# A change to a kernel

A Trainium2 kernel in Tile for eight cores. Each change is traced through the code before it is run; then its result is given, and at the end why.

## The inputs

From the reference program:

~~~python
kernel_name = 'mk_seq_postln_d1_jaxref_r8_38d937'
~~~

The reference program's inputs, by name, type and shape, before any split over the cores:

~~~text
L0_attn_u: bfloat16 [4, 1024, 128]
L0_attn_W_in: bfloat16 [256, 128]
L0_attn_log_lambda: bfloat16 [256]
L0_attn_W_out: bfloat16 [128, 256]
L0_attn_D: bfloat16 [128]
L0_ffn_ln1_w: bfloat16 [128]
L0_ffn_ln2_w: bfloat16 [128]
L0_ffn_Wq: bfloat16 [128, 128]
L0_ffn_bq: bfloat16 [128]
L0_ffn_Wk: bfloat16 [128, 32]
L0_ffn_bk: bfloat16 [32]
L0_ffn_Wv: bfloat16 [128, 32]
L0_ffn_bv: bfloat16 [32]
L0_ffn_qn_w: bfloat16 [8]
L0_ffn_kn_w: bfloat16 [8]
L0_ffn_Wg: bfloat16 [8, 8]
L0_ffn_bg: bfloat16 [8]
L0_ffn_Wo: bfloat16 [128, 128]
L0_ffn_bo: bfloat16 [128]
L0_ffn_Wr: bfloat16 [128, 8]
L0_ffn_br: bfloat16 [8]
L0_ffn_W1: bfloat16 [8, 128, 512]
L0_ffn_b1: bfloat16 [8, 512]
L0_ffn_W2: bfloat16 [8, 256, 128]
L0_ffn_b2: bfloat16 [8, 128]
~~~

## The kernel

This version passes the check below.

~~~python
import numpy as np
import ml_dtypes
import concourse.bass as bass
from concourse import mybir
BF = mybir.dt.bfloat16
F32 = mybir.dt.float32
I32 = mybir.dt.int32
ACTF = mybir.ActivationFunctionType
ALU = mybir.AluOpType
P = 128
NEG = -1.0e30
FILL = 368
LIM = 60.0
LIM_BITS = int(np.float32((LIM / 8.0 ** 0.5) ** 0.5).view(np.int32))
def input_shard_spec():
    return {"L0_attn_u": (("core_a", "core_b"), None, None)}
def _tables():
    inv_freq = 1.0 / 10000.0 ** (np.arange(0, 8, 2, dtype=np.float64) / 8.0)
    rope = np.zeros((2, P, 4, 2, 3, 8), np.float32)
    p = np.arange(P)
    for par in range(2):
        for c in range(4):
            toks = [256 * c + 2 * p + par]
            for b in range(2):
                toks.append(128 * (2 * c + b) + 2 * (p % 64) + np.where(p < 64, par, 1 - par))
            for h in range(3):
                f = toks[h][:, None] * inv_freq[None, :]
                rope[par, :, c, 0, h, :] = np.concatenate([np.cos(f), np.cos(f)], 1)
                rope[par, :, c, 1, h, :] = np.concatenate([-np.sin(f), np.sin(f)], 1)
    causal = np.zeros((2, P, P), np.float32)
    for par in range(2):
        keys = 2 * (p % 64) + np.where(p < 64, par, 1 - par)
        causal[par] = np.where(keys[None, :] <= 2 * (p[:, None] % 64) + par, 0.0, NEG)
    bdmask = (p[:, None] // 8 == p[None, :] // 8).astype(np.float32)
    rep = (np.arange(8)[:, None] == p[None, :] % 8).astype(np.float32)
    keep = np.where(causal[:, 0:64] == 0.0, 3.0e38, 0.0).transpose(0, 2, 1)
    return rope, causal, keep, bdmask, rep
def kernel(tc, ins, outs):
    nc = tc.nc
    bf = ml_dtypes.bfloat16
    rope_np, causal_np, keep_np, bd_np, rep_np = _tables()
    rk_np = np.concatenate([rope_np.reshape(2, P, 192), causal_np, keep_np], 2)
    rope_d = nc.inline_tensor(rk_np.astype(bf), "rope_c")
    bd_d = nc.inline_tensor(bd_np.astype(bf), "bd_c")
    rep_d = nc.inline_tensor(rep_np.astype(bf), "rep_c")
    u, W_in, ll, W_out, D = (ins["L0_attn_" + n] for n in ("u", "W_in", "log_lambda", "W_out", "D"))
    (ln1_w, ln2_w, Wq, bq, Wk, bk, Wv, bv, qn_w, kn_w, Wg, bg, Wo, bo, Wr, br, W1, b1, W2, b2) = (
        ins["L0_ffn_" + n]
        for n in "ln1_w ln2_w Wq bq Wk bk Wv bv qn_w kn_w Wg bg Wo bo Wr br W1 b1 W2 b2".split()
    )
    out = outs[0]
    E_ = mybir.EngineType
    V, S, G, T = nc.vector, nc.scalar, nc.gpsimd, nc.tensor
    def col(ap):
        return ap[:].unsqueeze(1)
    def row(ap, n=P):
        return ap[:].partition_broadcast(n)
    with (
        tc.sbuf_pool(name="const", bufs=1) as cp,
        tc.sbuf_pool(name="work", bufs=2) as wp,
        tc.sbuf_pool(name="pt", bufs=4) as pp,
        tc.psum_pool(name="ps_s", bufs=2) as ps_s,
        tc.psum_pool(name="ps_a", bufs=1) as ps_a,
        tc.psum_pool(name="ps_m", bufs=3) as ps_m,
    ):
        def mm(o, l, r, start=True, stop=True, **k):
            return T.matmul(o, l, r, start=start, stop=stop, skip_group_check=True, **k)
        def psm(shape, dt=F32):
            return ps_m.tile(shape, dt, name="psm", tag="psm")
        def ct(shape, dt, name):
            return cp.tile(shape, dt, name=name)
        u_nat = ct([P, 8, P], BF, "u_nat")
        uv = u[0].rearrange("(b p) d -> p b d", p=P)
        win_nat = ct([P, 2, P], BF, "win_nat")
        wout_nat = ct([P, P, 2], BF, "wout_nat")
        llt = ct([P, 2], BF, "llt")
        Dt = ct([P, 1], BF, "Dt")
        l1 = ct([P, 2], BF, "l1")
        wqkv_n = ct([P, 192], BF, "wqkv_n")
        bqkv = ct([P, 192], BF, "bqkv")
        wqk = ct([P, 2, 8], BF, "wqk")
        rk = ct([P, 384], BF, "rk")
        sm8 = ct([8, 12], BF, "sm8")
        eyeb = ct([P, P], BF, "eyeb")
        eye = ct([P, P], F32, "eye")
        onec = ct([P, 1], BF, "onec")
        epsc = ct([P, 3], F32, "epsc")
        qpd = ct([P, 4, 4, 128], BF, "qpd")
        kpd = ct([P, 8, 128], BF, "kpd")
        vaug = ct([P, 8, 4, 9], BF, "vaug")
        lam = ct([P, 2], F32, "lam")
        oml = ct([P, 2], F32, "oml")
        el = ct([P, 2], F32, "el")
        winT = ct([P, 256], BF, "winT")
        uT = ct([P, 4, 2, 64, 2], BF, "uT")
        xs = [ct([P, 4, 2, 64, 2], BF, f"xs{h}") for h in range(2)]
        KT = ct([P, 8, 4, P], BF, "KT")
        Q4 = ct([P, 4, 4, P], BF, "Q4")
        x1b = ct([P, 4, P], F32, "x1b")
        x1s = ct([P, 4, P], F32, "x1s")
        rope = ct([P, 4, 2, 24, 8], BF, "rope")
        w8 = ct([P, 8], F32, "w8")
        woc = ct([P, 2, P], BF, "woc")
        wot = ct([P, 2, P], F32, "wot")
        wom = ct([P, 2], F32, "wom")
        Df = ct([P, 2], F32, "Df")
        dc = ct([P, P], BF, "dc")
        l1f = ct([P, 2], F32, "l1f")
        wqkv = ct([P, 192], BF, "wqkv")
        rep = ct([8, P], BF, "rep")
        bdm = ct([P, P], BF, "bdm")
        bo_b = ct([P, P], BF, "bo_b")
        wo_n = ct([P, P], BF, "wo_n")
        wr_n = ct([P, 8], BF, "wr_n")
        br_b = ct([P, 8], BF, "br_b")
        w1 = ct([P, 8, 512], BF, "w1")
        w2 = ct([P, 8, 2, P], BF, "w2")
        b1p = ct([16, 512], BF, "b1p")
        b2p = ct([16, P], BF, "b2p")
        wmax = ct([1, 1], F32, "wmax")
        run = ct([P, 9], F32, "run")
        tri = ct([P, 2, P], F32, "tri")
        smax = ct([P, 4, 16], F32, "smax")
        wz = ct([P, 512], BF, "wz")
        wgr = ct([8, 16, 8], BF, "wgr")
        wgbd = ct([P, P], BF, "wgbd")
        bgn = ct([P, 1], F32, "bgn")
        wrf = ct([P, 8], F32, "wrf")
        gather = [ct([P, 8, P], BF, f"gather{c}") for c in range(4)]
        mine = [ct([P, P], BF, f"mine{c}") for c in range(4)]
        rkv = rk[:, 0:192].rearrange("p (c t h d) -> p c t h d", c=4, t=2, h=3)
        kpv = kpd[:].rearrange("p b (g r) -> p b g r", g=4)
        qpv = qpd[:].rearrange("p c j (g r) -> p c (j g) r", g=4)
        spar = nc.gpsimd.partition_id() % 2
        tpar = nc.tensor.partition_id() % 2
        tpar = nc.tensor.snap(tpar)
        toth = nc.tensor.snap(1 - tpar)
        def half(t, c, sel):
            return t[:, c, :, :, bass.ds(sel, 1)]
        def loads():
            D_ = nc.sync.dma_start
            D_(out=u_nat[:, 0:2, :], in_=uv[:, 0:2, :])
            nc.scalar.dma_start(out=wqk[:, 1, :], in_=row(kn_w))
            D_(out=wqk[:, 0, :], in_=row(qn_w))
            nc.scalar.dma_start(out=llt[:], in_=ll[:].rearrange("(p h) -> p h", h=2))
            D_(out=win_nat[:], in_=W_in[:, :].rearrange("(p h) d -> p h d", h=2))
            S.preload_act_table_set("natural_log_exp_and_others")
            D_(out=wout_nat[:], in_=W_out[:, :].rearrange("d (p h) -> d p h", h=2))
            nc.gpsimd.dma_start(
                out=rk[:], in_=rope_d[bass.ds(spar, 1), :, :].rearrange("o p a -> (o p) a"),
            )
            G.memset(qpd[:, 2:4], 0.0)
            D_(out=Dt[:], in_=col(D))
            D_(out=u_nat[:, 2:4, :], in_=uv[:, 2:4, :])
            D_(out=wqkv_n[:, 0:128], in_=Wq[:, :])
            D_(out=wqkv_n[:, 128:160], in_=Wk[:, :])
            D_(out=wqkv_n[:, 160:192], in_=Wv[:, :])
            D_(out=l1[:, 0:1], in_=col(ln1_w))
            D_(out=u_nat[:, 4:6, :], in_=uv[:, 4:6, :])
            D_(out=bqkv[:, 0:128], in_=row(bq))
            D_(out=bqkv[:, 128:160], in_=row(bk))
            D_(out=bqkv[:, 160:192], in_=row(bv))
            D_(out=u_nat[:, 6:8, :], in_=uv[:, 6:8, :])
            D_(out=sm8[:, 2:3], in_=col(bg))
            D_(out=sm8[:, 3:11], in_=Wg[:, :])
            D_(out=rep[:], in_=rep_d[:, :])
            D_(out=bdm[:], in_=bd_d[:, :])
            D_(out=l1[:, 1:2], in_=col(ln2_w))
            D_(out=bo_b[:], in_=row(bo))
            D_(out=wo_n[:], in_=Wo[:, :])
            D_(out=wr_n[:], in_=Wr[:, :])
            D_(out=br_b[:], in_=row(br))
            D_(out=w1[:], in_=W1[:, :, :].rearrange("e d f -> d e f"))
            D_(out=w2[:], in_=W2[:, :, :].rearrange("e (h f) d -> f e h d", h=2))
            D_(out=b1p[0:8, :], in_=b1[:, :])
            D_(out=b2p[8:16, :], in_=b2[:, :])
        def expand_rope(c):
            for t in range(2):
                wr_ = wp.tile([P, 1, 8], F32, name="wr_")
                G.tensor_tensor(wr_[:, 0, :], rkv[:, c, t, 0, :], w8[:], ALU.mult)
                G.tensor_copy(rope[:, c, t, 0:16, :], wr_[:].to_broadcast([P, 16, 8]))
            for t in range(2):
                G.tensor_copy(
                    rope[:, c, t, 16:24, :].rearrange("p (b g) d -> p b g d", b=2),
                    rkv[:, c, t, 1:3, :].unsqueeze(2).to_broadcast([P, 2, 4, 8]),
                )
        heads = {}
        def head_in(c):
            pt = psm([P, 1024], BF)
            for b in range(2):
                T.transpose(pt[:, 128 * b : 128 * b + 128], u_nat[:, 2 * c + b, :], eyeb[:])
            S.activation(uT[:, c].rearrange("p a b c -> p (a b c)"), pt[:, 0:256], ACTF.Copy)
        def head_proj(c):
            heads[c] = up = ps_s.tile([P, 2, 256], F32, name="hd", tag="sps")
            for h in range(2):
                mm(up[:, h, :], winT[:, 128 * h : 128 * h + 128], uT[:, c].rearrange("p a b c -> p (a b c)"))
        def head_out(c):
            up = cp.tile([P, 2, 256], F32, name=f"up{c}")
            S.activation(up[:], heads[c][:], ACTF.Copy)
            heads[c] = up
        def scan(c, h):
            up = heads[c]
            init = 0.0 if c == 0 else xs[h][:, c - 1, 1, 63, 1:2]
            V.tensor_tensor_scan(
                xs[h][:, c].rearrange("p a b c -> p (a b c)"),
                lam[:, h : h + 1].to_broadcast([P, 256]),
                up[:, h, :], init, ALU.mult, ALU.add,
            )
        def prep(c, lite=False):
            yield 0
            zc = psm([P, 512])
            zcv = zc[:, 0:256].rearrange("p (b s i) -> p b s i", b=2, s=2)
            sels = ((0, tpar), (1, toth))
            for s_, sel in sels:
                mm(zcv[:, :, s_, :], dc[:], half(uT, c, sel), start=(s_ == 0), stop=False)
                mm(zcv[:, :, s_, :], eyeb[:], half(uT, c, sel), start=False, stop=False)
            for h in range(2):
                for s_, sel in sels:
                    mm(zcv[:, :, s_, :], woc[:, h, :], half(xs[h], c, sel), start=False, stop=(h == 1))
            yield 1
            z32 = wp.tile([P, 2, 2, 64], F32, name="z32")
            zv = z32[:].rearrange("p a b c -> p (a b c)")
            if c < 2:
                S.activation(zv, zc[:, 0:256], ACTF.Copy)
            else:
                V.tensor_copy(zv, zc[:, 0:256])
            yield 0
            zof = wp.tile([P, 2, 64], F32, name="zof")
            zcb = wp.tile([P, 3, 2, 64], BF, name="zcb")
            zcv2 = zcb[:].rearrange("p k b i -> p k (b i)")
            zsq = wp.tile([P, 3, 2, 64], BF, name="zsq")
            zsv = zsq[:].rearrange("p k b i -> p k (b i)")
            V.tensor_copy(zcb[:, 0:2].rearrange("p k b i -> p (k b i)"), zv)
            if c < 2:
                S.activation(zsq[:, 0:2].rearrange("p k b i -> p (k b i)"), zv, ACTF.Square)
            else:
                V.tensor_tensor(zsq[:, 0:2].rearrange("p k b i -> p (k b i)"), zv, zv, ALU.mult)
            V.tensor_copy(zcb[:, 2], zcb[:, 0:2, 0, :])
            V.tensor_copy(zsq[:, 2], zsq[:, 0:2, 0, :])
            G.tensor_copy(zof[:], z32[:, :, 0, :])
            yield 1
            qk = zc
            st = zc[:, 256:259]
            zo = zc[:, 260:388]
            for b in range(2):
                mm(st[:, b : b + 1], zsv[:, b], onec[:])
            for b in range(2):
                o = qk[:, 128:256].rearrange("p (t b n) -> p b t n", t=2, b=2)[:, b]
                mm(o, zcv2[:, b], wqkv[:, 128:192].rearrange("p (t n) -> p t n", t=2))
            mm(qk[:, 0:128], zcv2[:, 2], wqkv[:, 0:128])
            mm(st[:, 2:3], zsv[:, 2], onec[:])
            if c >= 2 and not lite:
                T.transpose(zo, zof[:].rearrange("p b i -> p (b i)"), eye[:])
            yield 1
            vv = wp.tile([P, 4], F32, name="vv")
            S.activation(vv[:, 0:3], st, ACTF.Ln, scale=1.0 + 1e-6, bias=epsc[:, 0:1])
            av = wp.tile([P, 4], F32, name="av")
            S.activation(av[:, 0:3], vv[:, 0:3], ACTF.Exp, scale=-0.5)
            S.activation(vv[:, 3:4], st[:, 2:3], ACTF.Ln, bias=epsc[:, 1:2])
            S.activation(av[:, 3:4], vv[:, 3:4], ACTF.Exp, scale=-0.5)
            yield 1
            yield 2
            X = wp.tile([P, 192], BF, name="X")
            V.scalar_tensor_tensor(X[:, 0:128], qk[:, 0:128], av[:, 2:3], bqkv[:, 0:128], ALU.mult, ALU.add)
            for b in range(2):
                V.scalar_tensor_tensor(
                    X[:, 128 + 32 * b : 160 + 32 * b], qk[:, 128 + 32 * b : 160 + 32 * b], av[:, b : b + 1],
                    bqkv[:, 128:160], ALU.mult, ALU.add,
                )
            sq = wp.tile([P, 192], BF, name="sq")
            V.tensor_tensor(sq[:], X[:], X[:], ALU.mult)
            t1 = wp.tile([P, 192], BF, name="t1")
            V.tensor_tensor(t1[:], X[:], rope[:, c, 0].rearrange("p h d -> p (h d)"), ALU.mult)
            ss = wp.tile([P, 24], F32, name="ss")
            V.tensor_reduce(ss[:], sq[:].rearrange("p (h d) -> p h d", d=8), mybir.AxisListType.X, ALU.add)
            for b in range(2):
                V.scalar_tensor_tensor(
                    vaug[:, 2 * c + b, :, 0:8],
                    qk[:, 192 + 32 * b : 224 + 32 * b].rearrange("p (g d) -> p g d", d=8), av[:, b : b + 1],
                    bqkv[:, 160:192].rearrange("p (g d) -> p g d", d=8), ALU.mult, ALU.add,
                )
            yield 1
            if c < 2 and not lite:
                T.transpose(zo, zof[:].rearrange("p b i -> p (b i)"), eye[:])
            t2 = wp.tile([P, 192], BF, name="t2")
            t2v = t2[:].rearrange("p (h a d) -> p h a d", a=2, d=4)
            Xv = X[:].rearrange("p (h a d) -> p h a d", a=2, d=4)
            rv = rope[:, c, 1].rearrange("p h (a d) -> p h a d", a=2)
            for a in range(2):
                V.tensor_tensor(t2v[:, :, a, :], Xv[:, :, 1 - a, :], rv[:, :, a, :], ALU.mult)
            V.tensor_tensor(t1[:], t1[:], t2[:], ALU.add)
            yield 1
            yield 2
            S.activation(ss[:], ss[:], ACTF.Ln, scale=1.0 / 8, bias=epsc[:, 2:3])
            rr = wp.tile([P, 24], F32, name="rr")
            S.activation(rr[:], ss[:], ACTF.Exp, scale=-0.5)
            yield 1
            yield 2
            V.tensor_tensor(
                kpv[:, 2 * c : 2 * c + 2, :, 0:8],
                t1[:, 128:192].rearrange("p (b g d) -> p b g d", b=2, d=8),
                rr[:, 16:24].rearrange("p (b g) -> p b g", b=2).unsqueeze(3).to_broadcast([P, 2, 4, 8]),
                ALU.mult,
            )
            V.tensor_tensor(
                qpd[:, c].rearrange("p j (g r) -> p j g r", g=4)[:, :, :, 0:8],
                t1[:, 0:128].rearrange("p (g j d) -> p j g d", j=4, d=8),
                rr[:, 0:16].rearrange("p (g j) -> p j g", j=4).unsqueeze(3).to_broadcast([P, 4, 4, 8]),
                ALU.mult,
            )
            if c and not lite:
                V.tensor_scalar(x1s[:, c, :], zo, av[:, 3:4], None, ALU.mult)
            yield 1
            tk = psm([P, 1024], BF)
            if c == 0:
                tq = ps_s.tile([P, 2, 512], F32, name="tq", tag="sps")[:, 0, :].bitcast(BF)
            elif c == 1:
                tq = psm([P, 1024], BF)
            else:
                tq = tk[:, 256:768]
            for b in range(2):
                T.transpose(tk[:, 128 * b : 128 * b + 128], kpd[:, 2 * c + b, :], eyeb[:])
            for j in range(4):
                T.transpose(tq[:, 128 * j : 128 * j + 128], qpd[:, c, j, :], eyeb[:])
            yield 1
            def keys(g):
                r = slice(32 * g, 32 * g + 32)
                o, i = KT[r, 2 * c : 2 * c + 2, g, :], tk[r, 0:256].rearrange("p (b k) -> p b k", b=2)
                if c == 0 and g < 2:
                    S.activation(o, i, ACTF.Copy)
                else:
                    V.tensor_copy(o, i)
            keys(0)
            keys(1)
            if c == 1:
                S.activation(Q4[:, c].rearrange("p j q -> p (j q)"), tq[:, 0:512], ACTF.Copy)
            else:
                V.tensor_copy(Q4[:, c].rearrange("p j q -> p (j q)"), tq[:, 0:512])
            keys(2)
            keys(3)
            if c == 0 and not lite:
                V.tensor_scalar(x1s[:, c, :], zo, av[:, 3:4], None, ALU.mult)
            yield 1
        units = [(c, kb, gp) for c in range(4) for kb in range(2 * c + 2) for gp in range(2)]
        accs, prs, Os, spss = {}, {}, {}, {}
        busy = []
        def late(i):
            c, kb, gp = units[i]
            return kb >= 2 * c and (0 < c < 3)
        def score(i):
            c, kb, gp = units[i]
            q0 = 64 if kb == 2 * c + 1 else 0
            sps = spss[i] = ps_s.tile([P, 2, 4, P], F32, name="sps", tag="sps")
            for gi in range(2):
                mm(sps[:, gi, :, q0:128], KT[:, kb, 2 * gp + gi, :], Q4[:, c, :, q0:128], stop=kb < 2 * c or late(i))
                if kb >= 2 * c and not late(i):
                    mm(sps[:, gi, :, q0 : q0 + 64], rk[:, 192:320],
                       eyeb[:, 0:64].unsqueeze(1).to_broadcast([P, 4, 64]), start=False)
        def score_bound():
            V.tensor_reduce(wmax[:], wqk[0:1].rearrange("p a b -> p (a b)"), mybir.AxisListType.X, ALU.max,
                            apply_absolute_value=True)
        def big_scores():
            v = nc.values_load(wmax[:].bitcast(I32), engines=[E_.PE, E_.Activation, E_.DVE, E_.Pool])
            return v > LIM_BITS
        def row_max(c):
            for j in range(4):
                for b in range(c + 1):
                    t = ps_s.tile([P, 2, 4, P], F32, name="smx", tag="sps")
                    for k in range(2):
                        mm(t[:, k], Q4[:, c, j, :], KT[:, 2 * b + k, :, :])
                    if b == c:
                        V.tensor_tensor(t[:], t[:], tri[:].unsqueeze(2).to_broadcast([P, 2, 4, P]), ALU.add)
                    V.tensor_reduce(
                        smax[:, b, 4 * j : 4 * j + 4], t[:].rearrange("p b g k -> p g b k"), mybir.AxisListType.XY, ALU.max,
                    )
            V.tensor_reduce(
                qpv[:, c, :, 8], smax[:, 0 : c + 1, :].rearrange("p b h -> p h b"), mybir.AxisListType.X, ALU.max, negate=True,
            )
        def expo(i):
            c, kb, gp = units[i]
            q0 = 64 if kb == 2 * c + 1 else 0
            sps = spss.pop(i)
            pr = prs[i] = pp.tile([P, 2, 4, P], BF, name="pr")
            S.activation(
                pr[:].rearrange("p a j q -> p (a j) q")[:, :, q0:128],
                sps[:].rearrange("p a j q -> p (a j) q")[:, :, q0:128],
                ACTF.Exp,
            )
            if late(i):
                dq = pr[:].rearrange("p a j q -> p (a j) q")[:, :, q0 : q0 + 64]
                G.tensor_tensor(dq.bitcast(mybir.dt.int16), dq.bitcast(mybir.dt.int16),
                                rk[:, 320:384].bitcast(mybir.dt.int16).unsqueeze(1).to_broadcast([P, 8, 64]), ALU.min)
        def fill(c, k=1):
            for _ in range(k):
                mm(accs[c][:, 144 : 144 + FILL], eyeb[:], wz[:, 0:FILL], start=False, stop=False)
        def weigh(i):
            c, kb, gp = units[i]
            q0 = 64 if kb == 2 * c + 1 else 0
            pr = prs.pop(i)
            if c not in accs:
                accs[c] = ps_a.tile([P, 512], F32, name="acc", tag="acc")
            acc = accs[c][:, 0:144].rearrange("p (h d) -> p h d", d=9)
            last = kb == 2 * c + 1
            for gi in range(2):
                g = 2 * gp + gi
                for j in range(4):
                    mm(
                        acc[q0:128, 4 * g + j, :], pr[:, gi, j, q0:128], vaug[:, kb, g, :],
                        start=(kb == 0 and g == 0 and j == 0), stop=last,
                    )
            if busy:
                busy.clear()
            elif not (last and (gp == 1 or c == 3)):
                fill(c)
            if last and gp == 1:
                rden = wp.tile([P, 16], F32, name="rden")
                V.reciprocal(rden[:], acc[:, :, 8])
                O = Os[c] = wp.tile([P, 16, 8], BF, name="O")
                V.tensor_tensor(O[:], acc[:, :, 0:8], rden[:].unsqueeze(2).to_broadcast([P, 16, 8]), ALU.mult)
        def post(c):
            O = Os.pop(c)
            tail = c == 3
            def idle(k):
                if tail:
                    fill(3, k)
            pa = psm([P, 512])
            oT_ = pa[:, 0:64].bitcast(BF)
            T.transpose(oT_, O[:].rearrange("p h d -> p (h d)"), eyeb[:])
            G.tensor_tensor(x1b[:, c, :], x1s[:, c, :], bo_b[:], ALU.add)
            yield 1
            OT = wp.tile([P, P], BF, name="OT")
            V.tensor_copy(OT[:], oT_)
            yield 1
            gp_ = pa[:, 128:256]
            mm(gp_, wgbd[:], OT[:])
            xT = ps_s.tile([P, 512], F32, name="xT", tag="sps")[:, 0:128] if tail else pa[:, 0:128]
            if tail:
                mm(xT, x1b[:, c, :], eye[:], start=True, stop=False)
            idle(5)
            yield 1
            tg = wp.tile([P, P], F32, name="tg")
            S.activation(tg[:], gp_, ACTF.Exp, bias=bgn[:], scale=-1.0)
            yield 0 if tail else 1
            S.activation(tg[:], tg[:], ACTF.Ln, bias=1.0)
            yield 0
            S.activation(tg[:], tg[:], ACTF.Exp, scale=-1.0)
            yield 1
            if tail:
                yield 2
            og = wp.tile([P, P], BF, name="og")
            V.tensor_tensor(og[:], tg[:], OT[:], ALU.mult)
            yield 1
            if not tail:
                mm(xT, x1b[:, c, :], eye[:], start=True, stop=False)
            mm(xT, wo_n[:], og[:], start=False, stop=True)
            ao = pa[:, 256:384]
            mm(ao, og[:], wo_n[:])
            idle(2)
            yield 1
            xTf = wp.tile([P, P], F32, name="xTf")
            S.activation(xTf[:], xT, ACTF.Copy)
            x2 = wp.tile([P, P], F32, name="x2")
            V.tensor_tensor(x2[:], ao, x1b[:, c, :], ALU.add)
            junk = wp.tile([P, P], F32, name="junk")
            ms = wp.tile([P, 1], F32, name="ms")
            V.tensor_tensor_reduce(
                out=junk[:], in0=x2[:], in1=x2[:], op0=ALU.mult, op1=ALU.add, scale=1.0 / P, scalar=1e-6,
                accum_out=ms[:],
            )
            yield 1
            yield 2
            xTb = wp.tile([P, P], BF, name="xTb")
            V.tensor_scalar(xTb[:], xTf[:], l1f[:, 1:2], None, ALU.mult)
            lg = pa[:, 384:392]
            mm(lg, xTf[:], wrf[:])
            idle(5)
            r2 = wp.tile([P, 1], F32, name="r2")
            lm = wp.tile([P, 1], F32, name="lm")
            s2 = wp.tile([P, 1], F32, name="s2")
            S.activation(lm[:], ms[:], ACTF.Ln)
            S.activation(r2[:], lm[:], ACTF.Exp, scale=-0.5)
            S.activation(s2[:], lm[:], ACTF.Exp, scale=0.5)
            x12 = wp.tile([P, P], F32, name="x12")
            G.tensor_tensor(x12[:], x1s[:, c, :], x2[:], ALU.add)
            yield 1
            yield 2
            lgs = wp.tile([P, 8], F32, name="lgs")
            V.scalar_tensor_tensor(lgs[:], lg, r2[:], br_b[:], ALU.mult, ALU.add)
            V.tensor_tensor_scan(run[:, 1:9], lgs[:], lgs[:], run[:, 0:1], ALU.max, ALU.max)
            top = wp.tile([P, 2, 9], F32, name="top")
            V.tensor_scalar(top[:, 1, :], run[:], run[:, 8:9], r2[:], ALU.is_ge, ALU.mult)
            V.tensor_scalar(top[:, 0, :], run[:], run[:, 8:9], None, ALU.is_ge)
            oh = wp.tile([P, 16], BF, name="oh")
            V.tensor_tensor(oh[:].rearrange("p (a e) -> p a e", a=2), top[:, :, 1:9], top[:, :, 0:8], ALU.subtract)
            yield 1
            mk = wp.tile([P, 8, P], BF, name="mk")
            hm = wp.tile([P, 8, P], BF, name="hm")
            mb = [None, None]
            def mask(i):
                t = ps_s.tile([P, 2, 4, P], F32, name="mbs", tag="sps")[:, 0] if tail else psm([P, 4, P])[:]
                mb[i] = t
                for e in range(4):
                    k = 8 + 4 * i + e
                    mm(mb[i][:, e, :], oh[:, k : k + 1].to_broadcast([P, P]), eyeb[:])
            def mask_out(i):
                if i == 0 or tail:
                    S.activation(mk[:, 4 * i : 4 * i + 4, :], mb[i], ACTF.Copy)
                else:
                    V.tensor_copy(mk[:, 4 * i : 4 * i + 4, :], mb[i])
            def mask_in(i):
                for e in ((0, 2), (2, 4)) if tail and i == 0 else ((0, 4),):
                    r = slice(4 * i + e[0], 4 * i + e[1])
                    V.tensor_tensor(
                        hm[:, r, :], mb[i][:, e[0] : e[1], :] if tail else mk[:, r, :],
                        xTb[:].unsqueeze(1).to_broadcast([P, e[1] - e[0], P]), ALU.mult,
                    )
            yield 2
            yield 2
            mask(0)
            oT = pa[:, 400:464].bitcast(BF)
            if tail:
                mask(1)
            T.transpose(oT[0:16, :], oh[:], eyeb[:])
            ohT = wp.tile([16, P], BF, name="ohT")
            if tail:
                yield 0
                mask_in(0)
                mask_in(1)
                mask_out(0)
                mask_out(1)
                V.tensor_copy(ohT[:], oT[0:16, :])
            else:
                yield 1
                mask_out(0)
                V.tensor_copy(ohT[:], oT[0:16, :])
                yield 1
                mask(1)
                yield 1
                mask_in(0)
                mask_out(1)
                mask_in(1)
            yield 1
            uu = psm([P, 4, P])
            def up_(e):
                busy.append(0)
                for f in range(4):
                    mm(uu[:, f, :], w1[:, e, 128 * f : 128 * f + 128], hm[:, e, :],
                       start=(e == 0 and f == 0), stop=False)
            for e in range(8):
                up_(e)
                if e < 7:
                    yield 1
            for f in (2, 3, 0, 1):
                mm(uu[:, f, :], b1p[:, 128 * f : 128 * f + 128], ohT[:], start=False, stop=True)
            yy = pa[:, 0:128]
            mm(yy, ohT[:], b2p[:], start=True, stop=False)
            yield 0
            idle(6)
            yield 1
            tt = wp.tile([P, 2, P], F32, name="tt")
            parts = (0, 1) if tail else (slice(0, 2),)
            for h in parts:
                S.activation(tt[:, h], uu[:, 2:4][:, h], ACTF.Exp, scale=-1.0)
            yield 0
            for h in parts:
                S.activation(tt[:, h], tt[:, h], ACTF.Ln, bias=1.0)
            yield 0
            for h in parts:
                S.activation(tt[:, h], tt[:, h], ACTF.Exp, scale=-1.0)
            yield 1
            yield 2
            yield 2
            act = wp.tile([P, 2, P], BF, name="act")
            if not tail:
                V.tensor_tensor(act[:], tt[:], uu[:, 0:2, :], ALU.mult)
            else:
                V.tensor_tensor(act[:, 0], tt[:, 0], uu[:, 0, :], ALU.mult)
            yield 0
            am = wp.tile([P, 2, 8, P], BF, name="am")
            def am_(h, a=0, b=8):
                V.tensor_tensor(
                    am[:, h, a:b], mk[:, a:b], act[:, h, :].unsqueeze(1).to_broadcast([P, b - a, P]), ALU.mult
                )
            def down(h):
                busy.append(0)
                for e in range(8):
                    mm(yy, am[:, h, e, :], w2[:, e, h, :], start=False, stop=(h == 1 and e == 7))
            if c < 2:
                am_(0)
                yield 1
                yield 2
                am_(1)
                down(0)
                yield 1
                yield 2
            else:
                am_(0, 0, 4)
                yield 0
                am_(0, 4, 8)
                yield 0
                if tail:
                    V.tensor_tensor(act[:, 1], tt[:, 1], uu[:, 1, :], ALU.mult)
                am_(1, 0, 4)
                if not tail:
                    yield 0
                    down(0)
                    yield 0
                am_(1, 4, 8)
                yield 0
                if tail:
                    down(0)
            down(1)
            yield 1
            yield 2
            z2 = wp.tile([P, P], F32, name="z2")
            V.scalar_tensor_tensor(z2[:], yy, s2[:], x12[:], ALU.mult, ALU.add)
            yield 0
            bs = wp.tile([P, 6], F32, name="bs")
            V.bn_stats(bs[:], z2[:])
            yield 0
            mv = wp.tile([P, 2], F32, name="mv")
            V.bn_aggr(mv[:], bs[:])
            yield 1
            yield 2
            rf = wp.tile([P, 1], F32, name="rf")
            S.activation(rf[:], mv[:, 1:2], ACTF.Ln, bias=epsc[:, 1:2])
            S.activation(rf[:], rf[:], ACTF.Exp, scale=-0.5)
            if c == 2:
                nm = wp.tile([P, 2], F32, name="nm")
                G.tensor_scalar(nm[:, 0:1], mv[:, 0:1], -1.0, None, ALU.mult)
                S.activation(nm[:, 1:2], nm[:, 0:1], ACTF.Copy, scale=rf[:])
                S.activation(mine[c][:], z2[:], ACTF.Identity, scale=rf[:], bias=nm[:, 1:2])
            else:
                yield 1
                yield 2
                V.tensor_scalar(mine[c][:], z2[:], mv[:, 0:1], rf[:], ALU.subtract, ALU.mult)
            send(c)
        ov = out[:, :, :].rearrange("b (c p s) d -> c p b (s d)", c=4, s=2)
        def send(c):
            with tc.collective(replica_groups=[list(range(8))], shared_outs=[gather[c][:]], sems=1) as cc:
                (recv,) = cc.sems
                inc = cc.remote_dma_broadcast_einops(gather[c][:], mine[c][:], remote_sem=recv, repeat="R p f -> S p R f")
                cc.wait_inc(recv, inc, acquire=[gather[c][:]])
            nc.sync.dma_start(out=ov[c], in_=gather[c][:].rearrange("p (b s) d -> p b (s d)", s=2))
        def late_weights():
            V.tensor_copy(wgr[:], sm8[:, 3:11].unsqueeze(1).to_broadcast([8, 16, 8]))
            V.tensor_copy(l1f[:, 1:2], l1[:, 1:2])
            V.tensor_scalar(wrf[:], wr_n[:], l1f[:, 1:2], None, ALU.mult)
            yield
            pt = psm([P, 512])
            mm(pt[:, 0:128], rep[:], wgr[:].rearrange("p a b -> p (a b)"))
            mm(pt[:, 128:129], rep[:], sm8[:, 2:3])
            yield
            V.tensor_tensor(wgbd[:], pt[:, 0:128], bdm[:], ALU.mult)
            V.tensor_scalar(bgn[:], pt[:, 128:129], -1.0, None, ALU.mult)
            yield
        def warm(k):
            t = psm([P, 512])
            for _ in range(k):
                mm(t[:], eyeb[:], wz[:])
        def step(g, n=1):
            for _ in range(n):
                while next(g, 1) == 2:
                    pass
        def advance(g):
            while next(g, 1) == 0:
                pass
        def first():
            pt = psm([P, 1024], BF)
            for h in range(2):
                T.transpose(pt[:, 128 * h : 128 * h + 128], win_nat[:, h, :], eyeb[:])
            V.tensor_copy(winT[:], pt[:, 0:256])
            S.activation(el[:], llt[:], ACTF.Exp, scale=-1.0)
            S.activation(
                KT[:, 0:4].rearrange("p b g k -> p b (g k)"), wz[:].unsqueeze(1).to_broadcast([P, 4, 512]), ACTF.Copy,
            )
            V.tensor_scalar_add(el[:], el[:], 1.0)
            V.reciprocal(lam[:], el[:])
            V.tensor_scalar(oml[:], lam[:], -1.0, 1.0, ALU.mult, ALU.add)
            head_proj(0)
            pt = psm([P, 1024], BF)
            for h in range(2):
                T.transpose(pt[:, 128 * h : 128 * h + 128], wout_nat[:, :, h], eyeb[:])
            for h in range(2):
                S.activation(wot[:, h, :], pt[:, 128 * h : 128 * h + 128], ACTF.Copy, scale=oml[:, h : h + 1],
                             accum_out=wom[:, h : h + 1])
            scan(0, 0)
            V.tensor_copy(Df[:, 0:1], Dt[:])
            V.tensor_scalar(Df[:, 1:2], Dt[:], 1.0 / P, 1.0 / P, ALU.mult, ALU.add)
            V.tensor_scalar(dc[:], eye[:], Df[:, 0:1], Df[:, 1:2], ALU.mult, ALU.subtract)
            scan(0, 1)
            V.tensor_scalar(wom[:], wom[:], 1.0 / P, None, ALU.mult)
            for h in range(2):
                V.tensor_scalar(woc[:, h, :], wot[:, h, :], wom[:, h : h + 1], None, ALU.subtract)
        def ones():
            G.memset(kpv[:, :, :, 8], 1.0)
            G.memset(vaug[:, :, :, 8], 1.0)
        def w8_():
            G.tensor_tensor(w8[:], wqk[:, 0, :], wqk[:, 1, :], ALU.mult)
            G.tensor_scalar(w8[:], w8[:], 8.0 ** -0.5, None, ALU.mult)
        def wqkv_():
            V.tensor_copy(l1f[:, 0:1], l1[:, 0:1])
            V.tensor_scalar(wqkv[:], wqkv_n[:], l1f[:, 0:1], None, ALU.mult)
        def take_max():
            first()
            ones()
            w8_()
            wqkv_()
            G.memset(KT[:, 4:8], 0.0)
            G.memset(tri[:], 0.0)
            G.memset(tri[0:64, 1, :], NEG)
            for b in range(2):
                r = slice(64 * b, 64 * b + 64)
                G.tensor_copy(tri[r, b, :], rk[r, 192:320])
            for c in range(4):
                if c:
                    head_in(c)
                    head_proj(c)
                    for h in range(2):
                        scan(c, h)
                expand_rope(c)
                for _ in prep(c, lite=True):
                    pass
                row_max(c)
        with tc.manual_schedule(engines={E_.PE, E_.Activation, E_.DVE, E_.Pool}):
            W = (2, 1, 2, 2, 2)
            V.memset(eyeb[:], 0.0)
            G.affine_select(eyeb[:], eyeb[:], pattern=[[-1, P]], compare_op=ALU.not_equal, fill=1.0, base=0,
                            channel_multiplier=1)
            V.memset(onec[:], 1.0 / P)
            for k, e in enumerate((1e-11, 1e-5, 1e-6)):
                V.memset(epsc[:, k : k + 1], e)
            V.memset(run[:, 0:1], -3.0e38)
            V.memset(wz[:], 0.0)
            V.memset(b1p[:], 0.0)
            V.memset(b2p[:], 0.0)
            loads()
            V.tensor_copy(eye[:], eyeb[:])
            V.memset(kpd[:], 0.0)
            V.memset(qpd[:, 0:2], 0.0)
            score_bound()
            head_in(0)
            big = big_scores()
            with tc.If(big):
                take_max()
            first()
            head_in(1)
            warm(2)
            head_proj(1)
            ones()
            w8_()
            expand_rope(0)
            pr_ = [prep(c) for c in range(4)]
            p0, p1 = pr_[0], pr_[1]
            head_in(2)
            step(p0, 2)
            wqkv_()
            scan(1, 0)
            step(p0, 2)
            head_proj(2)
            expand_rope(1)
            step(p0)
            head_out(2)
            step(p0)
            scan(1, 1)
            head_in(3)
            step(p1, 3)
            scan(2, 0)
            step(p0)
            step(p1)
            head_proj(3)
            step(p0, 2)
            step(p1, 2)
            step(p0)
            step(p0)
            step(p0)
            head_out(3)
            G.memset(KT[:, 4:8], 0.0)
            expand_rope(2)
            expand_rope(3)
            n = len(units)
            lw = late_weights()
            gens = [(3, pr_[2]), (6, pr_[3])]
            scans = {0: (2, 1), 2: (3, 0), 3: (3, 1)}
            begin = {0: 6, 1: 14, 2: 26}
            score(0)
            for i in range(n):
                c = units[i][0]
                short = c in (1, 2) and units[i][1] == 2 * c + 1
                live = [g for t, g in gens if i >= t]
                if i >= n - 2:
                    live = []
                expo(i)
                if i + 1 < n:
                    if units[i + 1][0] != c:
                        step(pr_[c + 1], 40)
                    score(i + 1)
                if i < 4:
                    step(p1, 2)
                for g in live:
                    advance(g)
                if i >= 2:
                    weigh(i - 2)
                    k = units[i - 2][0]
                    if k != units[i - 1][0]:
                        gens.append((begin[k], post(k)))
                if i < 4:
                    step(p1)
                if i in scans:
                    scan(*scans[i])
                if 3 <= i < 6:
                    next(lw)
                for g in () if short else live:
                    advance(g)
            weigh(n - 2)
            weigh(n - 1)
            p2, p3 = gens[-1][1], post(3)
            for q, k in (
                (p2, 1), (p3, 1), (p2, 2), (p3, 2),
                (p3, 1), (p2, 1), (p3, 1), (p2, 1), (p3, 1), (p2, 1),
                (p3, 1), (p2, 1), (p3, 3), (p2, 1), (p3, 1),
                (p2, 2), (p3, 1), (p2, 1), (p3, 1), (p2, 1), (p3, 8), (p2, 1),
                (p3, 4), (p2, 2), (p3, 1), (p2, 2), (p3, 20),
            ):
                step(q, k)
~~~

## The check

Each version is built for the chip and then run in the instruction-level simulator with its race detector on. The run must end, and the outputs must be finite and agree with the reference within bounds. A version can fail by a data race, a semaphore race, a deadlock, NaN or inf, wrong values, a read of memory that it has not written, or a refusal by the build. The simulator fills memory that was never written with NaN and refuses most reads of bytes that still belong to an earlier tile. Tile gives a tile its slot at its first write; tiles of one tag take their slots in the order in which the code first writes them, while other ready work may be reordered; a deadlock over slots is found when the kernel is built. The race detector takes semaphore waits and drains, with what follows from them, as order. Queue order serves between TensorE's matmuls and transposes, except in the row-tile case below; on another engine it does not order a compute instruction's write after an earlier compute instruction's read, whatever the distance. It also counts as data races, when nothing orders them, two engines on one PSUM bank and 32-partition quadrant, reads included; two matmuls from different row tiles of one tiling mode into one bank and quadrant; and two Pool instructions in which different Q7 cores both read or both write the same 16 partitions, the cores being counted from each operand's start partition. A wait on an engine's compute instruction covers its earlier compute instructions. Most reads of SBUF or PSUM bytes last written under another tensor's name are refused, padding included.

## Change 1, to the kernel above

~~~diff
--- before.py
+++ after.py
@@ -780,7 +780,7 @@
             expand_rope(3)
             n = len(units)
             lw = late_weights()
-            gens = [(3, pr_[2]), (6, pr_[3])]
+            gens = [(3, pr_[2]), (10, pr_[3])]
             scans = {0: (2, 1), 2: (3, 0), 3: (3, 1)}
             begin = {0: 6, 1: 14, 2: 26}
             score(0)
@@ -797,7 +797,7 @@
                     score(i + 1)
                 if i < 4:
                     step(p1, 2)
-                for g in live:
+                for g in () if short else live:
                     advance(g)
                 if i >= 2:
                     weigh(i - 2)
@@ -810,7 +810,7 @@
                     scan(*scans[i])
                 if 3 <= i < 6:
                     next(lw)
-                for g in () if short else live:
+                for g in live:
                     advance(g)
             weigh(n - 2)
             weigh(n - 1)
~~~

### Trace

1. The diff, hunk by hunk. Hunk 1 changes the start of `prep(3)` from i=6 to i=10; it touches when that generator takes its `zc` and `tk` tiles (tag `psm`, 3 bufs) and its `work` tiles. Hunk 2 makes the advance before `weigh` skip units where `short` is true. Hunk 3 makes the advance after `weigh` run always. No shape, index or semaphore changes.

2. Units by hand: c=0 is 0–3, c=1 is 4–11, c=2 is 12–23, c=3 is 24–39. `short` holds at i=10, 11, 22, 23. In those trips each generator still gets one advance, now after `weigh`; other trips give two. Per-trip counts of the running generators are therefore unchanged.

3. Is `prep(3)` finished before its consumer? It has 13 stops, which are called A1–A13: A1 writes `zc`, A3 writes the statistics and `zo`, A11 has the last read of `zc` (`V.tensor_scalar(x1s[:, c, :], zo, ...)`), A12 takes `tk`, A13 copies it. From i=10: A1; i=11: A2; i=12: A3, A4; i=13: A5, A6; i=14: A7, A8; i=15: A9, A10; i=16: A11, A12; i=17: A13. `score(24)` comes at i=23 behind `step(pr_[c + 1], 40)`. Data is in time, and its inputs come from `scan(3, 1)` at i=3.

4. What does the later start do to the three `psm` slots? Before the change, A11 and A12 fell at i=12 and A13 at i=13, so `prep(3)` held nothing from i=14 on. Now `zc` of `prep(3)` is held from i=10 until the DVE read at i=16.

5. `post(0)` starts at i=6. Its stops: B1 `pa`, B2 `OT`, B3 `gp_`, B4 and B5 the exponentials, B6 `og`, B7 `mm`, B8/B9, B10/B11, B12 `oh`, B13/B14 idle, B15 `mask(0)`, B16 `mask_out(0)`, B17 `mask(1)`, B18 `mask_in(0)`, `mask_out(1)`, `mask_in(1)`. i=6–9 reach B8, i=10 B9, i=11 B10, i=12 B12, i=13 B14. Hence i=14 runs B15 and B16; i=15 runs B17 and B18. Its `pa` lives until `z2` reads `yy`, at i=25.

6. Trip i=14, first advances in list order: `prep(3)` A7, `post(0)` B15, then `post(1)` B1, since `begin[1]` is 14. Live `psm` tiles are `zc3`, `pa0`, `mb0`; `pa1` is a fourth. Does this already lock? The first write of `pa1`, a PE transpose, has to await `mask_out(0)`. That copy is on ScalarE, needs only the earlier `mask(0)` matmuls, and nothing ahead of it on ScalarE needs `pa1`. This one only delays: `pa1` inherits the slot of `mb0`.

7. Trip i=15. Live: `zc3`, `pa0`, `pa1`, all three slots. `prep(3)` A9 runs the ScalarE `Ln`/`Exp`, freeing nothing. `post(0)` B17 calls `mask(1)`, whose `psm([P, 4, P])` needs a slot at its first matmul. Which tile can go? `pa0` goes at i=25 and `pa1` later still. `zc3` goes with the DVE `x1s` multiply of i=16.

8. Can DVE reach that multiply? The second half of i=15 runs B18, with `i == 1` and `tail` false: `V.tensor_copy(mk[:, 4 * i : 4 * i + 4, :], mb[i])`. It reads `mb[1]`, so it needs the `mask(1)` matmuls. The block `manual_schedule(engines={E_.PE, E_.Activation, E_.DVE, E_.Pool})` takes the written order for PE and DVE. So PE stops at `mask(1)` for the slot of `zc3`, DVE stops at `mask_out(1)` for PE, and the `x1s` multiply stands behind `mask_out(1)` on DVE. This is a closed cycle. The Trainium skill, on the architecture, says that each engine has its own instruction stream and meets others only by semaphores, so no other engine breaks it.

9. Would the former timing escape the same count? At i=14 it had `pa0`, `mb0`, `pa1`; at i=15 `pa0`, `pa1`, `mb1`; at i=16 `uu` replaced `mb1`. Three each time, consistent with the passing version.

10. Other places: `work` tags of `prep(3)` are shared only with `prep(2)`, which ended at i=9, and two bufs suffice. The swapped skip at i=22 and 23 keeps `post` counts the same. `sps` tiles are not used by `prep(3)` or by the non-tail posts, so they are unaffected.

11. Weighing: no race or stale read shows up, whereas the `psm` cycle of steps 7 and 8 is certain if PE and DVE keep written order. Only freedom to lift the `x1s` multiply ahead of `mask_out(1)` would avoid it. The forecast is a deadlock over PSUM slots, found at the build.

Verdict before the run: it deadlocks (chance of passing: 5 in 100).

### Result

The version deadlocked.

~~~text
concourse.bass_interp.DeadlockException: Deadlock detected!
Tile psm_1411 (needed by I-1412, InstMatmult from kernel.py::67) is waiting for a slot of tag 'psm' (without tag= or offset=, a tile's tag is its name) of pool 'ps_m' (bufs=3); all of that tag's slots are held by psm_1150, psm_1259, psm_1386.
If the tiles on a line above must be live at the same time, raise bufs= for their tag or give some of them another tag.
Core 0, ins I-1413, InstMatmult from kernel.py::67 deadlocked waiting for instruction I-1412, InstMatmult from kernel.py::67 to start in instruction I-1413
Core 0, ins I-1414, InstMatmult from kernel.py::67 deadlocked waiting for instruction I-1412, InstMatmult from kernel.py::67 to start in instruction I-1414
Core 0, ins I-1419, InstMatmult from kernel.py::67 deadlocked waiting for instruction I-1417, InstMatmult from concourse/kernels/
~~~

## Trying a fix

Steps 7 and 8 found it: psm_1411, first written by I-1412, is `mask(1)` of `post(0)`; holders psm_1150, psm_1259 and psm_1386 are, by creation order, likely `pa0`, `zc3` and `pa1`. The message's last line is cut. Moving `begin[1]` to 17 keeps the change whole.

~~~diff
--- before.py
+++ after.py
@@ -783,5 +783,5 @@
             gens = [(3, pr_[2]), (10, pr_[3])]
             scans = {0: (2, 1), 2: (3, 0), 3: (3, 1)}
-            begin = {0: 6, 1: 14, 2: 26}
+            begin = {0: 6, 1: 17, 2: 26}
             score(0)
             for i in range(n):
~~~

At i=15 only `zc3`, `pa0` and one mask tile are live; at i=16 `pa0`, `uu` and `tk`; at i=17 A13 frees `tk` before `pa1`. Starting at 16 would still leave `tk` without a slot. `post(1)` needs 40 advances and trips 17 to 37 give exactly 40, so its send still happens, without margin. Its overlap with `post(2)` never needs a fourth tile. A miscount is the main risk. Chance of passing: 88 in 100.

The patched version was refused by the build.

~~~text
(TensorTensor: I-1187)Source Kernel "test_kernel:timed_kernel"File "kernel.py",line 391 [ERROR] [NCC_EBIR039] Integer operation min with dtype int16 not supported on Pool engine - This operation/dtype combination is not supported on Pool engine. Bitwise ops (and, or, xor, not) are only supported on DVE for 32-bit integers. abs_value_int is a unary op and not valid for TensorTensor.
~~~

### A second try, on top of the first

The run shows no slot message: the build refuses another operation, so the first patch is not shown wrong, nor proved by a full run. I-1187 is a TensorTensor with an integer `min` of dtype int16 on Pool. The only such line is in `expo`: `G.tensor_tensor(dq.bitcast(mybir.dt.int16), ...)`, run where `late(i)` holds, that is units 8 to 11 and 20 to 23; I-1187 is likely unit 8. Change 1 did not write that line. The mask needs no integers: `dq` holds exponentials, never negative, and `keep_np` gives 0 or 3.0e38, so a bf16 minimum yields 0 or the value itself, and turns an overflow at a masked key into 0. DVE takes it, as its operands are in SBUF and bf16. No other int16 line is printed.

~~~diff
--- before.py
+++ after.py
@@ -389,6 +389,5 @@
             if late(i):
                 dq = pr[:].rearrange("p a j q -> p (a j) q")[:, :, q0 : q0 + 64]
-                G.tensor_tensor(dq.bitcast(mybir.dt.int16), dq.bitcast(mybir.dt.int16),
-                                rk[:, 320:384].bitcast(mybir.dt.int16).unsqueeze(1).to_broadcast([P, 8, 64]), ALU.min)
+                V.tensor_tensor(dq, dq, rk[:, 320:384].unsqueeze(1).to_broadcast([P, 8, 64]), ALU.min)
         def fill(c, k=1):
             for _ in range(k):
~~~

The refused pair of integer type and Pool is gone, and the masked values stay the same. The new DVE instruction waits only for the exponential of its own unit, whose scores PE wrote a trip earlier, so it closes no cycle with the `psm` slots. The remaining risks are a further refusal that the build had not reached and the exact count of 40 advances for `post(1)`. Chance of passing: 86 in 100.

The patched version passed the check.

The run confirms both patches together; the patched version was not run on a chip. The later `post(1)` cures the slot cycle for the check and keeps change 1 whole, but gives up three trips of overlap between `post(1)` and `prep(3)` or `post(0)`, with no advance to spare. The bf16 minimum moves work from Pool to DVE. The first edit did not pass alone, and the second was not run alone. The original, printed as passing, holds the refused int16 line too.

## Why change 1 failed

The rule comes from the code (`bufs=3`, and `manual_schedule` listing PE and DVE) and the first message: a tile may wait for a slot only if the read that frees it is not written behind work on its engine that needs the waiting tile. The original start at 6 put the `x1s` multiply at i=12 and the last `tk` copies at i=13, so `prep(3)` held no `psm` tile once `post(1)` began at i=14. With the start at 10, the patch puts the protection on the other side, by holding back `pa` of `post(1)` until those copies are written.

Change 1 left that line alone, and the original, printed as passing, has it as well. The runs do not show what let it through there. They show only that the refusal came once the slot cycle was gone, and that it went with the bf16 minimum on DVE.

On a chip. The build stops while the instructions are being ordered, so no program exists and nothing reaches a chip.

The trace in hindsight. The forecast was right, by the real cause. Steps 7 and 8 decided it. The message's three holders fit that count and settle step 11's doubt whether the multiply could be lifted. The int16 refusal of the first try is a separate matter, which the trace did not raise.

Two side remarks are false. Step 2, "other trips give two": at i=38 and 39 `live = []`, so none is given. Step 10, "shared only with `prep(2)`": every `prep(c)` uses those `work` tags, `prep(0)` and `prep(1)` included. Neither bears on the fault. The counts of 13 stops for `prep` and of B17 and B18 at i=15 for `post(0)` hold. The patched version rests on the same kind of count.

To carry over. When a change shifts a generator's start under a manual schedule, recount each trip's live tiles of every tag whose slots it shares, and check that the read freeing a slot is not written behind work on its engine that needs the tile waiting for that slot.
